# A change to a kernel

A Trainium2 kernel in raw Bass. Each change is traced through the code before it is run; then its result is given, and at the end why.

## The inputs

The reference program's inputs, by name, type and shape:

~~~text
x: float32 [100000, 32]
src: int32 [25000]
dst: int32 [25000]
edge_attr_10: float32 [25000, 10]
edge_attr_3: float32 [25000, 3]
edge_weight: float32 [25000]
L0_gnn_W1: float32 [10, 16]
L0_gnn_W2: float32 [16, 896]
L1_gnn_Wq: float32 [4, 32, 32]
L1_gnn_Wk: float32 [4, 32, 32]
L1_gnn_Wv: float32 [4, 32, 32]
L1_gnn_Wout: float32 [32, 32]
~~~

## The kernel

This version passes the check below. Parts that the changes do not touch are left out, as marked.

~~~python
import numpy as np
import concourse.bass as bass
from concourse import mybir
from contextlib import ExitStack
F32 = mybir.dt.float32
I32 = mybir.dt.int32
BF16 = mybir.dt.bfloat16
F16 = mybir.dt.float16
ALU = mybir.AluOpType
ACT = mybir.ActivationFunctionType
AX = mybir.AxisListType.X
P = 128
FEAT = 32
# ... lines 14 to 23 left out
def build_gnn(nc, x, src, dst, attr10, attr3, weight, W1, W2, Wq, Wk, Wv, Wout, out):
    N = x.shape[0]
    E = src.shape[0]
    GA = 7
    T = -(-E // P)
    T = -(-T // (4 * GA)) * (4 * GA)
    TAIL = E - (P - 1) * T
    NG = T // GA
# ... lines 32 to 36 left out
    NR = 2 * GA
    SLOTS = 6
    UNITS = 5
    KU = SLOTS * VU
    TACT = 3
    NDV = GA - 1
    CH = 7
    NCH = UNITS * GA // CH
    DP = 124
    RPP = N // DP
    DR = -(-RPP // NG)
    ND = NG
    DLAST = RPP - (ND - 1) * DR
    DREM = N - DP * RPP
    assert 0 < TAIL <= T and NG % 2 == 0 and GA % 2 == 1 and NCH % 2 == 1 and T % GA == 0 and 0 < DLAST < DR and DREM <= DP and HEADS == 4
    assert N <= 4 * 25600 and UNITS * GA == CH * NCH
    HALF = T // 2
    CT = 14
    NCHUNK = T // CT
    PAIRS = CT // 2
    HALVES = (range(0, PAIRS // 2), range(PAIRS // 2, PAIRS))
    assert NCHUNK * CT == T and CT % 2 == 0 and HALF <= P and 2 * T <= 512
    NONE_ROW = P * T
# ... lines 60 to 68 stand in the diff
    LEAD1 = 4
    AHEAD = 23
    LEAD2 = 8
    NPS = NCHUNK - C1
    NB = 4
    BW = NB * GA
    NBLK = NG // NB
    assert NBLK * NB == NG
    assert ND == 2 * NP and 1 < NPS < NP - 1
    ctx = ExitStack()
    with ctx:
        def sb(name, shape, dt=F32):
            return ctx.enter_context(nc.sbuf_tensor(name, shape, dt))
        def pb(name, cols=512):
            return ctx.enter_context(nc.psum_tensor(name, [P, cols], F32))
        def sem(name):
            return ctx.enter_context(nc.semaphore(name))
        def part(area, at, *dims, parts=P):
            n = int(np.prod(dims))
            v = area[0:parts, at:at + n]
            names = "abcd"[:len(dims)]
            return v.rearrange(f"p ({' '.join(names)}) -> p {' '.join(names)}", **dict(zip(names, dims))) \
                if len(dims) > 1 else v
# ... lines 92 to 102 left out
        is_last = sb("is_last", [P, T])
        holds = sb("holds", [P, T])
# ... lines 105 to 113 left out
        run = sb("run", [P, T, FEAT])
        agg = sb("agg_or_stacks", [P, T * FEAT])
        h1d_area = sb("h1d_or_products", [P, T * FEAT])
        run_flat = run[:, :, :].rearrange("p t f -> p (t f)")
        aggr = part(agg, 0, T, FEAT)
        h1d = part(h1d_area, 0, T, FEAT)
        at = 0
        stack = part(agg, at, SLOTS * NR * ROW // 2).bitcast(BF16).rearrange("p (n s c) -> p n s c", s=SLOTS, c=VU)
        at += SLOTS * NR * ROW // 2
        stackT = [part(agg, at, UNITS * GA * P // 2, parts=KU).bitcast(BF16).rearrange("c (u e) -> c u e", e=P),
# ... lines 124 to 135 left out
        assert at <= T * FEAT
        hflat = hrow.rearrange("p t u c -> p (t u) c")
        assert ROW * 2 == UNITS * VU
        prod = part(h1d_area, 0, 2 * GA, HID, OG)
        at = 2 * GA * HID * OG
# ... lines 141 to 144 left out
        assert at <= T * FEAT
# ... lines 146 to 160 left out
        at = HEADS * T
# ... lines 162 to 169 left out
        assert at <= 4 * HEADS * T
        at = 0
# ... lines 172 to 181 left out
        assert at <= T * FEAT
# ... lines 183 to 195 left out
        xin = sb("xin", [P, 2, DR, FEAT])
        dcen = sb("dcen", [P, DR, FEAT])
        dsqr = sb("dsqr", [P, DR, FEAT])
        dstat = sb("dstat", [P, 4, DR])
# ... lines 200 to 209 left out
        stat_b = sb("stat_b", [P, 2, 4, GA])
        stat_d = part(late, CT * P // 2, 4, T)
        fixrow = sb("fixrow", [P, FEAT])
        ends = sb("ends", [P, 2, FEAT])
        carry = sb("carry", [P, 2, FEAT])
# ... lines 215 to 219 left out
        first_far = stat_d[:, 0, :]
        last_far = stat_d[:, 1, :]
        at = 0
# ... lines 223 to 236 left out
        src_turned = part(run_flat, at, 2, P, parts=HALF)
# ... lines 238 to 246 left out
        wqkvT = part(run_flat, at, 3, P, parts=FEAT)
        at += 3 * P
        wout = part(run_flat, at, FEAT, parts=FEAT)
        at += FEAT
        gu = part(run_flat, at, 2, P, parts=FEAT)
        at += 2 * P
        assert at <= T * FEAT
        at = 0
        w2s = part(h1d_area, at, HID, OG, parts=SC)
        at += HID * OG
        w2d = part(h1d_area, at, HID, MOUT, parts=VU)
        at += HID * MOUT
        w2e = part(h1d_area, at, HID, MOUT, parts=VU)
        at += HID * MOUT
        w2v = part(h1d_area, at, HID, MOUT, parts=VU)
        at += HID * MOUT
        w2s_rest = part(h1d_area, at, HID, OG, parts=SC)
        at += HID * OG
        w2v_rest = part(h1d_area, at, HID, MOUT, parts=VU)
        at += HID * MOUT
        w2s_part = part(h1d_area, at, 3 * HID * OG // 2, parts=SC).bitcast(BF16).rearrange(
            "p (a j o) -> p a j o", a=3, o=OG)
        at += 3 * HID * OG // 2
        w2v_part = part(h1d_area, at, 3 * HID * MOUT // 2, parts=VU).bitcast(BF16).rearrange(
            "p (a j o) -> p a j o", a=3, o=MOUT)
        at += 3 * HID * MOUT // 2
        zero_row = part(h1d_area, at, FEAT)
        at += FEAT
        assert at <= 2 * GA * HID * OG
        small = pb("small")
        turn = [pb("turnA"), pb("turnB")]
        tens = [pb("tens0", 1024), pb("tens1", 1024)]
# ... lines 279 to 284 stand in the diff
        at += T
        first_run_p = part(sums, at, T)
        at += T
        assert at <= 512
        ysum = part(small, 0, GA, FEAT)
        ytmp = part(small, GA * FEAT, FEAT, GA)
        assert 2 * GA * FEAT <= 512
        s_pad = sem("edge_list_pads_set")
        s_padf = sem("feature_pads_set")
        s_dst = sem("dst_loaded")
        s_src = sem("src_loaded")
        s_prev = sem("dst_before_loaded")
        s_borders = sem("borders_loaded")
        s_feat = sem("edge_features_loaded")
        s_wz = sem("weight_buffers_zeroed")
        s_wl = sem("weights_loaded")
        s_w2p = sem("w2_parts_ready")
        s_w2 = sem("w2_stacks_loaded")
        s_wT = sem("attention_weights_turned")
        s_wTs = sem("turned_weights_on_sbuf")
        s_gps = sem("folded_weights_ready")
        s_gsb = sem("folded_weights_on_sbuf")
        s_gbd = sem("block_weights_loaded")
# ... lines 308 to 385 left out
        s_q = sem("query_ready")
# ... lines 387 to 409 left out
        def cols(ap, g, n=GA):
            return ap[:, g * n:(g + 1) * n]
        def past(g, n):
            return g > n
        def fits(g):
            return g < NG
        def spread(ap, axis, dims):
            full = [slice(None)] * (len(ap.shape) + 1)
            full[axis] = None
            return ap[tuple(full)].to_broadcast(dims)
# ... lines 420 to 427 left out
        def _(sp):
# ... lines 429 to 445 left out
            for place, which in enumerate((0, 0, 1, 1, 2, 0)):
# ... lines 447 to 450 left out
            xrows = x[0:DP * RPP, :].rearrange("(p r) f -> p (r f)", p=DP)
            orows = out[0:DP * RPP, :].rearrange("(p r) f -> p (r f)", p=DP)
            def rows_of(d):
                return DLAST if d == ND - 1 else DR
            def slice_of(rows, d, n):
                return rows[:, d * (DR * FEAT):(d * DR + n) * FEAT]
            def load(d):
                n = rows_of(d)
                if d > 1:
                    sp.wait_ge(s_dout[d % 2], d // 2 * 16)
                sp.dma_start(xin[0:DP, d % 2, 0:n, :].rearrange("p r f -> p (r f)"), slice_of(xrows, d, n)
                             ).then_inc(s_xl[d % 2], 16)
                if n == DLAST:
                    sp.dma_start(xin[0:DREM, d % 2, DLAST, :], x[DP * RPP:N, :]).then_inc(s_xl[d % 2], 16)
            def store(d):
                n = rows_of(d)
                sp.wait_ge(s_ddone, d + 1)
                sp.dma_start(slice_of(orows, d, n), xin[0:DP, d % 2, 0:n, :].rearrange("p r f -> p (r f)")
                             ).then_inc(s_dout[d % 2], 16)
                if n == DLAST:
                    sp.dma_start(out[DP * RPP:N, :], xin[0:DREM, d % 2, DLAST, :]).then_inc(s_dout[d % 2], 16)
            def store_runs(i):
                a, b = MARKS[i] * GA, MARKS[i + 1] * GA
                sp.wait_ge(s_runc, MARKS[i + 1])
                sp.dma_start(rs_rows[:, a:b], run[:, a:b]).then_inc(s_rs, 16)
            load(0)
            load(1)
            sp.wait_ge(s_zero, 1)
            sp.dma_start(rs[NONE_ROW:NONE_ROW + P, :], zero_row).then_inc(s_zeroD, 16)
            sp.wait_ge(s_srcS, 1)
            for a in range(2):
                sp.dma_start(src_cols[a * HALF:(a + 1) * HALF, :], src_turned[:, a, :]).then_inc(s_srcD, 16)
            sp.wait_ge(s_srcD, 32)
            src_flat = src_cols.rearrange("(o t) e -> o (t e)", o=1)
            def spread_src(c):
                rows = src_flat[:, c * (CT * P):(c + 1) * (CT * P)]
                sp.dma_start(vb[:, :], rows.to_broadcast([P, CT * P])).then_inc(s_vb, 16)
            spread_src(0)
            for g, d in SLICE1.items():
                store(d)
                load(d + 2)
                if g in MARKS[1:]:
                    store_runs(MARKS.index(g) - 1)
            store_runs(len(MARKS) - 2)
            for c in range(1, C1 + 1):
                sp.wait_ge(s_S, c)
                spread_src(c)
# ... lines 498 to 503 stand in the diff
                    spread_src(g // 2 + (C1 + 1))
                if g in SLICE2:
                    store(SLICE2[g])
                if g - 2 in SLICE2 and SLICE2[g - 2] + 2 < ND:
                    load(SLICE2[g - 2] + 2)
            sp.wait_ge(s_dout[0], 16 * (ND // 2))
            sp.wait_ge(s_dout[1], 16 * (ND // 2 + 1))
        @block.gpsimd
        def _(pool):
            nc.gpsimd.memset(ident[:], 0.0).then_inc(s_id0, 1)
            nc.gpsimd.iota(row_base[:], [[0, 1]], base=0, channel_multiplier=T).then_inc(s_base, 1)
            nc.gpsimd.iota(no_row_i[:], [[0, 1]], base=NONE_ROW, channel_multiplier=1).then_inc(s_base, 1)
            pool.wait_ge(s_id0, 1)
            nc.gpsimd.affine_select(out=ident[:], in_=ident[:], compare_op=ALU.not_equal, fill=1.0, base=0,
                                    pattern=[[-1, P]], channel_multiplier=1).then_inc(s_id, 1)
            pool.wait_ge(s_id, 1)
            nc.gpsimd.tensor_copy(identb[:], ident[:]).then_inc(s_id, 1)
            def paced(t):
                if t == 10:
                    pool.wait_ge(s_gsb, 1)
                elif t == 11:
                    pool.wait_ge(s_w2p, 1)
                elif t == 12:
                    pool.wait_ge(s_cen, 1)
                elif t == 13:
                    pool.wait_ge(s_h, 1)
                elif t == 14:
                    pool.wait_ge(s_hi, 1)
# ... lines 532 to 539 left out
            for t in range(T):
# ... lines 541 to 544 left out
                for side, idx in enumerate((idx_s, idx_d)):
# ... lines 546 to 558 left out
            for t in range(T):
# ... lines 560 to 567 left out
                nc.gpsimd.indirect_dma_start(
                    aggr[:, t, :], None, rs, bass.IndirectOffsetOnAxis(ap=ridx[:, t:t + 1], axis=0)
                ).then_inc(s_rsg[g % LEAD2], 16)
            pool.wait_ge(s_dout[0], 16 * (ND // 2))
            pool.wait_ge(s_dout[1], 16 * (ND // 2 + 1))
            for t in range(T):
                if t % GA == 0:
                    pool.wait_ge(s_orow, t // GA + 1)
                nc.gpsimd.indirect_dma_start(
                    out, bass.IndirectOffsetOnAxis(ap=sidx[:, t:t + 1], axis=0), aggr[:, t, :], None,
# ... lines 578 to 586 left out
        def _(act):
            act.wait_ge(s_wz, 1)
            loads = []
            def load(dest, source):
                act.dma_start(dest, source).then_inc(s_wl, 16)
                loads.append(1)
            w2_rows = W2.rearrange("j (i u w) -> i u j w", i=7, w=MOUT)
            WA_S, WB_S, WA_G, WB_G, WC, WD, WE = range(7)
            load(w2d, w2_rows[WD])
            load(w2e, w2_rows[WE])
            for rows, plan in ((slice(0, VU), (WA_S, WA_G, WC)), (slice(VU, SC), (WB_S, WB_G, WE))):
                for col, which in enumerate(plan):
                    load(w2s[rows, :, col * MOUT:(col + 1) * MOUT], w2_rows[which])
            for t in range(GA):
                load(w1bd[t * EMB:(t + 1) * EMB, t * HID:(t + 1) * HID], W1)
            for a, w in enumerate((Wq, Wk, Wv)):
                load(wqk[:, a, :], w.rearrange("h f o -> (h f) o"))
            load(wout, Wout)
            assert len(loads) == N_LOADS
# ... lines 606 to 628 left out
            def dense_square(d):
                act.wait_ge(s_dcen, d + 1)
                nc.scalar.activation(dsqr[0:DP], dcen[0:DP], ACT.Square).then_inc(s_dsq, 1)
            def dense_deviation(d):
                act.wait_ge(s_dvar, d + 1)
                nc.scalar.activation(dstat[0:DP, 2, :], dstat[0:DP, 1, :], ACT.Sqrt, bias=eps[0:DP, 0:1],
                                     scale=1.0 / FEAT).then_inc(s_dstd, 1)
            def stage_emb(n):
                nc.scalar.copy(embB[:], cols(emb, n)).then_inc(s_embB, 1)
# ... lines 638 to 646 left out
            def first_parts(n):
                act.wait_ge(s_h, n + 1)
                nc.scalar.copy(stack[:, :, 0:SLOTS:2, :], spread(hflat, 2, [P, UNITS * GA, 3, VU])).then_inc(s_hi, 1)
            def second_parts(n):
                act.wait_ge(s_r1, n + 1)
                nc.scalar.copy(stack[:, :, 1:4:2, :], spread(rest, 2, [P, UNITS * GA, 2, VU])).then_inc(s_mid, 1)
# ... lines 653 to 657 left out
            def multiply(g, b):
# ... lines 659 to 661 left out
                bank = tens[(b + TACT) % 2][:, :].rearrange("p (a c) -> p a c", a=2)
                for j in range(HID):
                    last = nc.scalar.activation(prod[:, 2 * TACT:2 * TACT + 2, j, :], bank[:, :, j * OG:(j + 1) * OG],
                                                ACT.Copy, scale=hid[:, b, TACT, j:j + 1])
                last.then_inc(s_tact, 1)
            def flags(g, b):
                if past(g, 1):
                    act.wait_ge(s_run, g - 1)
                nc.scalar.copy(sameT[:, b, :, 1:], cols(same, g)[:, None, :].to_broadcast([P, FEAT, GA])
                               ).then_inc(s_same, 1)
            def gates(g):
                act.wait_ge(s_vmix, g + 1)
                nc.scalar.activation(gate[:, 0], outs[:, :, 0:VU], ACT.Tanh).then_inc(s_tanh, 1)
            def keep_run(g, b):
                act.wait_ge(s_run, g + 1)
                nc.scalar.copy(cols(run, g), runT[:, b, :, 1:].rearrange("p f t -> p t f")).then_inc(s_runc, 1)
            act.wait_ge(s_flags, 1)
            stage_emb(0)
            square(0)
            deviation(0)
            first_parts(0)
            second_parts(0)
            take_emb(0)
# ... lines 685 to 693 stand in the diff
                if next1:
                    first_parts(g + 1)
                    take_emb(g + 1)
                if past(g, 0):
                    gates(g - 1)
                if next1:
                    second_parts(g + 1)
                if next2:
                    stage_emb(g + 2)
                multiply(g, b)
                if next2:
                    square(g + 2)
                if g in SLICE1:
                    dense_square(SLICE1[g])
                if next1:
                    hidden(g + 1, 1 - b)
                    turned(g + 1, 1 - b, range(2))
                if next2:
                    deviation(g + 2)
                if g in SLICE1:
                    dense_deviation(SLICE1[g])
                if next1:
# ... lines 716 to 722 left out
                    turned(g + 1, 1 - b, range(4, NCH))
            group(0, 0)
            act.wait_ge(s_free0, 1)
            act.wait_ge(s_srcD, 32)
            act.wait_ge(s_gbd, 16 * 8)
            group(0, 1)
            for k in range(1, NP - 1):
                group(k, 0)
                group(k, 1)
            group(NP - 1, 0)
            group(NP - 1, 1)
            gates(NG - 1)
            keep_run(NG - 1, 1)
            def compare(c, pairs):
                of = cols(bias_q, c, CT)
                to = cols(greater, c, CT)
                for i in pairs:
                    act.wait_ge(s_diff, c * PAIRS + (i + 1))
                    bank = (sums, turn[1])[i % 2]
                    for j in range(2):
                        t = 2 * i + j
                        last = nc.scalar.activation(below[:, t % 4], bank[:, j * T:(j + 1) * T], ACT.Sigmoid,
                                                    bias=of[:, t:t + 1], scale=256.0, accum_out=to[:, t:t + 1])
# ... lines 746 to 751 stand in the diff
                nc.scalar.activation(cols(h1d, j, BW), cols(h1d, j, BW), ACT.Relu).then_inc(s_dq, 1)
            dst_square(0)
            dst_square(1)
            def src_square(g, b):
                act.wait_ge(s_bc, g + 1)
                if past(g, 1):
                    act.wait_ge(s_bv, g - 1)
                nc.scalar.activation(q1s[:, b], c1s[:, b], ACT.Square)
                nc.scalar.activation(cols(aggr, g), c1s[:, b], ACT.Relu).then_inc(s_bq, 1)
            def stage_rows(g):
                nc.scalar.copy(rows_blk.rearrange("p (t f) -> p t f", f=FEAT), cols(h1d, g)).then_inc(s_hdB, 1)
            def take_turned(g, b):
                act.wait_ge(s_hdT, g + 1)
                if past(g, 1):
                    act.wait_ge(s_q, g - 1)
                nc.scalar.copy(rowsT[:, b, 0, :], turn[0][:, 0:P])
                nc.scalar.copy(rowsT[0:3 * FEAT, b, 1, :], turn[0][0:3 * FEAT, P:2 * P]).then_inc(s_hdS, 1)
            def group2(k, b, found):
                g = k * 2 + b
                if g % NB == 0 and g // NB + 2 < NBLK:
                    dst_square(g // NB + 2)
                if g in SLICE2:
                    dense_square(SLICE2[g])
                if g in SLICE2:
                    dense_deviation(SLICE2[g])
                if g == NG - 7:
# ... lines 778 to 785 left out
            def dst_deviation():
                act.wait_ge(s_dv, NBLK)
                nc.scalar.activation(stat_d[:, 2, :], stat_d[:, 2, :], ACT.Sqrt, bias=eps[:, 0:1],
# ... lines 789 to 804 left out
            act.wait_ge(s_bv, NG)
            nc.scalar.activation(stat_d[:, 3, :], stat_d[:, 3, :], ACT.Sqrt, bias=eps[:, 0:1],
# ... lines 807 to 809 left out
            def take_weighted(g, b):
# ... lines 811 to 813 left out
                nc.scalar.copy(zT[:, b, 0:4, :].rearrange("c t e -> c (t e)"), tens[b][:, 0:4 * P])
                nc.scalar.copy(zT[:, b, 4:GA, :].rearrange("c t e -> c (t e)"), tens[b][:, 4 * P:GA * P]
                               ).then_inc(s_zS, 1)
            def output_flags(g, b):
                act.wait_ge(s_yfree, g + 1)
                nc.scalar.copy(yflagT[:, b, :, 1:], cols(same, g)[:, None, :].to_broadcast([P, FEAT, GA])
# ... lines 820 to 829 left out
        def _(pe):
# ... lines 831 to 866 left out
            def turn_units(n, b, chunks):
                pe.wait_ge(s_lo, n + 1)
                for c in chunks:
                    if past(n, 0) or c > 1:
                        pe.wait_ge(s_turned, n * NCH + (c - 1))
                    bank = turn[(b + c) % 2][0:KU, :].bitcast(BF16)
                    for i in range(CH):
                        mm = nc.tensor.transpose(bank[:, i * P:(i + 1) * P],
                                                 stack[:, c * CH + i].rearrange("p s c -> p (s c)"), identb[:])
                    mm.then_inc(s_turn, 1)
            def product(g, b, t):
# ... lines 878 to 884 left out
                bank = tens[(b + t) % 2]
                for i, u in enumerate((0, UNITS - 1)):
                    nc.tensor.matmul(bank[:, 0:HID * OG], stackT[b][:, UNITS * t + u, :],
                                     w_s[:, i].rearrange("c j o -> c (j o)"), start=(i == 0), stop=(i == 1))
                vec = bank[:, 512:512 + HID * OG].rearrange("p (j o) -> p j o", o=OG)
# ... lines 890 to 939 left out
            sum_first(NG - 1)
            sum_rest(NG - 1)
            def search(c, pairs):
                pe.wait_ge(s_S, c + 1)
                for i in pairs:
# ... lines 945 to 948 left out
                    bank = (sums, turn[1])[i % 2]
                    for j in range(2):
# ... lines 951 to 953 left out
                        nc.tensor.matmul(bank[:, j * T:(j + 1) * T], of, dhi[:], start=True, stop=False)
                        mm = nc.tensor.matmul(bank[:, j * T:(j + 1) * T], of, dlo[:], start=False, stop=True)
                    mm.then_inc(s_diff, 1)
            def cross(n, done):
                pe.wait_ge(s_ends, done + 1)
                if done == 0:
# ... lines 960 to 962 left out
                pe.wait_ge(s_carT, done + 1)
# ... lines 964 to 966 left out
            pe.wait_ge(s_tanh, NG)
            pe.wait_ge(s_vmix, NG)
# ... lines 969 to 978 left out
            def query(g, b):
# ... lines 980 to 982 left out
                nc.tensor.matmul(tens[b][:, 0:4 * P], rowsT[:, b, 0, :],
                                 gbd[:, :, :].rearrange("p t e -> p (t e)"), start=True, stop=True)
                nc.tensor.matmul(tens[b][:, 4 * P:GA * P], rowsT[0:3 * FEAT, b, 1, :],
                                 gbd[0:3 * FEAT, 0:3, :].rearrange("p t e -> p (t e)"),
                                 start=True, stop=True).then_inc(s_q, 1)
# ... lines 988 to 1008 left out
            def turn_weighted(g, b):
# ... lines 1010 to 1012 left out
                else:
                    pe.wait_ge(s_qfree, NG)
                for t in range(GA):
                    mm = nc.tensor.transpose(tens[b][:, t * P:(t + 1) * P], zbuf[:, b, t, :], ident[:])
# ... lines 1017 to 1040 left out
        def _(dve):
# ... lines 1042 to 1061 left out
            v.memset(dstat[:], 1.0)
# ... lines 1063 to 1077 left out
            v.tensor_reduce(length2, v3, AX, ALU.add).then_inc(s_vsq, 1)
# ... lines 1079 to 1084 left out
            v.tensor_copy(holds[:, 0:T - 1], same[:, 1:T])
            v.memset(holds[:, T - 1:T], 1.0)
            v.tensor_scalar(is_last[:], same[:, 1:T + 1], -1.0, 1.0, ALU.mult, ALU.add)
# ... lines 1088 to 1106 left out
            v.tensor_reduce(row_basef[:, 1:2], first_run[:], AX, ALU.add)
# ... lines 1108 to 1121 left out
            v.reciprocal(length2, length)
            v.drain()
            v.tensor_tensor(unit, unit, spread(length2, 2, [P, T, 3]), ALU.mult)
# ... lines 1125 to 1131 left out
            for which in range(3):
                for whole, left, parts in ((w2s, w2s_rest, w2s_part), (w2v, w2v_rest, w2v_part)):
                    v.tensor_copy(parts[:, which], whole if which == 0 else left)
                v.drain()
                for whole, left, parts in ((w2s, w2s_rest, w2s_part), (w2v, w2v_rest, w2v_part)):
                    if which < 2:
                        v.tensor_tensor(left, whole if which == 0 else left, parts[:, which], ALU.subtract)
                v.drain()
            v.drain().then_inc(s_w2p, 1)
            def row_sums(k, b):
                n = k * 2 + b
                dve.wait_ge(s_gath[n % LEAD1], (n // LEAD1 + 1) * (16 * NR))
                v.tensor_reduce(stat[:, 0, :], cols(xs, n).rearrange("p t s f -> p (t s) f"), AX, ALU.add)
            def centre(n):
                v.scalar_tensor_tensor(cen, cols(xs, n).rearrange("p t s f -> p (t s) f"), float(FEAT),
                                       spread(stat[:, 0, :], 2, [P, NR, FEAT]), ALU.mult, ALU.subtract
                                       ).then_inc(s_cen, 1)
            def variance(n):
                dve.wait_ge(s_sq, n + 1)
                v.tensor_reduce(stat[:, 1, :], sqr, AX, ALU.add).then_inc(s_var, 1)
            def normalize(n):
                dve.wait_ge(s_std, n + 1)
                v.reciprocal(stat[:, 3, :], stat[:, 2, :])
# ... lines 1155 to 1158 left out
                v.tensor_tensor(hrow[:, :, 0, :].rearrange("p t (s u) -> p t s u", s=2), ends_of[:, :, :, 0:MOUT],
                                spread(scale_of, 3, [P, GA, 2, MOUT]), ALU.mult)
# ... lines 1161 to 1165 left out
                v.tensor_tensor(vprod, hrow[:, :, 1:4, :].rearrange("p t k c -> p t c k"),
                                spread(cols(unit, n), 2, [P, GA, VU, 3]), ALU.mult)
                v.drain()
                v.tensor_reduce(hrow[:, :, 4, :], vprod, AX, ALU.add).then_inc(s_h, 1)
            def first_rest(n):
                dve.wait_ge(s_hi, n + 1)
                v.tensor_tensor(rest, hflat, stack[:, :, 0, :], ALU.subtract).then_inc(s_r1, 1)
            def third_part(n):
                dve.wait_ge(s_mid, n + 1)
                v.tensor_tensor(stack[:, :, SLOTS - 1, :], rest, stack[:, :, 1, :], ALU.subtract).then_inc(s_lo, 1)
            def halve_rest(g):
                v.drain()
                dve.wait_ge(s_tact, g + 1)
                v.tensor_tensor(prod[:, 2 * TACT:, 0:HID // 2, :], prod[:, 2 * TACT:, 0:HID // 2, :],
                                prod[:, 2 * TACT:, HID // 2:, :], ALU.add).then_inc(s_half2, 1)
            def halve(g):
                v.drain()
                if past(g, 0):
                    dve.wait_ge(s_sumA, g)
                v.tensor_tensor(first_half, prod[:, 0:2 * TACT, 0:HID // 2, :],
                                prod[:, 0:2 * TACT, HID // 2:, :], ALU.add).then_inc(s_half, 1)
            def multiply(g, b, t):
                dve.wait_ge(s_tens, g * GA + (t + 1))
                if t == 0:
                    dve.wait_ge(s_hid, g + 1)
                v.tensor_tensor(
                    prod[:, 2 * t:2 * t + 2],
# ... lines 1193 to 1214 stand in the diff
                v.tensor_tensor(xin[0:DP, d % 2], xin[0:DP, d % 2], dcen[0:DP], ALU.add).then_inc(s_ddone, 1)
            row_sums(0, 0)
            v.drain()
            centre(0)
            dve.wait_ge(s_prev, 32)
            v.tensor_scalar(dpart, dstf[:], float(N), None, ALU.min)
            v.tensor_copy(dstep, dprev_i)
            v.tensor_copy(first_dst[:], dstf[:, 0:1])
            v.drain()
            v.memset(first_dst[0:1, :], -1.0)
            v.tensor_tensor(dstep, dpart, dstep, ALU.subtract)
            v.drain()
            v.tensor_copy(dstep_i, dstep)
            v.drain()
            v.tensor_scalar(dpart_i, dstep_i, 9, None, ALU.arith_shift_right)
            v.drain()
            v.tensor_copy(dpart, dpart_i)
            v.drain()
            v.tensor_scalar(dhi[:], dpart, 128.0, None, ALU.mult)
            v.scalar_tensor_tensor(dstep, dpart, -512.0, dstep, ALU.mult, ALU.add)
            v.drain()
            v.tensor_scalar(dlo[:], dstep, 0.25, None, ALU.mult)
            v.drain().then_inc(s_free0, 1)
            variance(0)
# ... lines 1239 to 1248 stand in the diff
                                spread(cols(unit, g), 2, [P, GA, MOUT, 3]), ALU.mult)
                v.tensor_copy(msgT[:, :, 0:1], runT[:, 1 - b, :, GA:])
                v.drain()
                v.tensor_tensor(vmix[:], vmix[:], outs[:, :, OG:].rearrange("p t (k w) -> p t w k", k=3), ALU.add
                                ).then_inc(s_vmix, 1)
            def messages(g, b):
                dve.wait_ge(s_tanh, g + 1)
                v.tensor_tensor(gate[:, 1], gate[:, 0], spread(cols(wn, g), 2, [P, GA, VU]), ALU.mult)
                v.drain()
                v.tensor_copy(msgT[:, 0:MOUT, 1:].rearrange("p f t -> p t f"), gate[:, 1, :, 0:MOUT])
                v.tensor_tensor(msgT[:, MOUT:, 1:].rearrange("p (w k) t -> p t w k", k=3), vmix[:],
                                spread(gate[:, 1, :, MOUT:], 3, [P, GA, MOUT, 3]), ALU.mult)
                v.drain()
                dve.wait_ge(s_same, g + 1)
                if past(g, 1):
                    dve.wait_ge(s_runc, g - 1)
                v.tensor_tensor_scan(runT[:, b].rearrange("p f t -> p (f t)"),
                                     sameT[:, b].rearrange("p f t -> p (f t)"),
                                     msgT.rearrange("p f t -> p (f t)"), 0.0, ALU.mult, ALU.add).then_inc(s_run, 1)
            dve.wait_ge(s_w2, 16 * N_STACKS)
            dve.wait_ge(s_zeroD, 16)
            def group(k, b):
                g = k * 2 + b
# ... lines 1272 to 1280 left out
                if g - 1 in SLICE1:
                    dense_scale(SLICE1[g - 1])
                    dense_add(SLICE1[g - 1])
# ... lines 1284 to 1287 left out
                if g in SLICE1:
                    dense_sums(SLICE1[g])
# ... lines 1290 to 1295 left out
                if g in SLICE1:
                    if not past(g, 0):
                        v.drain()
                    dense_centre(SLICE1[g])
# ... lines 1300 to 1307 left out
                if g in SLICE1:
                    dense_variance(SLICE1[g])
# ... lines 1310 to 1317 left out
            halve_rest(NG - 1)
            outputs(NG - 1, 1)
            messages(NG - 1, 1)
            def search_steps(c):
                dve.wait_ge(s_vb, (c + 1) * 16)
                if past(c, 0):
                    dve.wait_ge(s_diff, c * PAIRS)
                else:
                    dve.wait_ge(s_sumA, NG)
                v.tensor_scalar(steps[:], vb[:], first_dst[:, 0:1], None, ALU.is_ge).then_inc(s_S, 1)
            def decode(c):
                dve.wait_ge(s_cnt, (c + 1) * PAIRS)
                above, parts = cols(greater, c, CT), parts_of
                v.tensor_copy(found_i[:], above)
                v.drain()
                v.tensor_copy(found_f[:, 0], found_i[:])
                v.drain()
                v.tensor_tensor(found_f[:, 1], above, found_f[:, 0], ALU.subtract)
                v.scalar_tensor_tensor(found_f[:, 0], parts, float(T), found_f[:, 0], ALU.mult, ALU.subtract)
                v.drain()
                v.tensor_scalar(found_f[:, 1], found_f[:, 1], 0.00124, None, ALU.is_gt)
                v.drain()
                v.scalar_tensor_tensor(found_f[:, 0], found_f[:, 0], no_row[:, 1:2], found_f[:, 1], ALU.add, ALU.mult)
                v.drain()
# ... lines 1342 to 1347 stand in the diff
                    v.memset(endT[0:n, 1, P - 1:P], -FAR)
                f0, f1 = (farT[0:n, 0], farT[0:n, 1]) if far else (flagT[0:n, 0], flagT[0:n, 1])
                k0, k1 = (farT[0:n, 2], farT[0:n, 3]) if far else (keepT[0:n, 0], keepT[0:n, 1])
                op = ALU.add if far else ALU.mult
                v.tensor_tensor(endT[0:n, 0, 1:P], f0[:, 1:P], small[0:n, 0:P - 1], op)
                v.tensor_tensor(endT[0:n, 1, 0:P - 1], f1[:, 0:P - 1], small[0:n, P + 1:2 * P], op)
                v.drain()
                init = -FAR if far else 0.0
                op1 = ALU.max if far else ALU.add
                v.tensor_tensor_scan(carryT[0:n, 0, :], k0, endT[0:n, 0, :], init, op, op1)
                v.tensor_tensor_scan(carryT[0:n, 1, ::-1], k1[:, ::-1], endT[0:n, 1, ::-1], init, op, op1)
                v.drain().then_inc(s_carT, 1)
                dve.wait_ge(s_car, done + 1)
                v.tensor_copy(carry[:, :, 0:n], small[:, 2 * P:2 * P + 2 * FEAT].rearrange(
                    "p (a n) -> p a n", a=2)[:, :, 0:n])
                if far:
                    v.memset(endT[0:n, 0, 0:1], 0.0)
# ... lines 1365 to 1370 stand in the diff
            v.tensor_tensor(fixrow[:], ends[:, 1, :], carry[:, 0, :], ALU.add).then_inc(s_fix, 1)
# ... lines 1372 to 1382 stand in the diff
                    search_steps(2 + f // 10)
# ... lines 1384 to 1426 stand in the diff
                v.tensor_reduce(cols(stat_d[:, 3, :], g), q1s[:, b], AX, ALU.add).then_inc(s_bv, 1)
# ... lines 1428 to 1438 stand in the diff
                    dense_add(SLICE2[g])
                v.drain()
                v.tensor_reduce(cols(score.rearrange("p h t -> p t h"), g), hprod, AX, ALU.add)
                if found and b == 1:
                    decode(k + C1)
                if g == NG - 4:
                    prepare()
            rows_scale, src_scale, both_scale = stat_d[:, 2, :], stat_d[:, 3, :], bias_q
            def prepare():
                dve.wait_ge(s_bd, 1)
                v.reciprocal(rows_scale, rows_scale)
                v.tensor_scalar(first_far, first_run[:], FAR, -FAR, ALU.mult, ALU.add)
                v.tensor_scalar(last_far, last_run[:], FAR, -FAR, ALU.mult, ALU.add)
# ... lines 1452 to 1458 stand in the diff
                group2(k, 0, True)
                group2(k, 1, True)
            for k in range(NPS, NP - 1):
                group2(k, 0, False)
                group2(k, 1, False)
            group2(NP - 1, 0, False)
            group2(NP - 1, 1, False)
            dve.wait_ge(s_bd, 2)
            v.reciprocal(src_scale, src_scale)
            v.drain()
            v.tensor_tensor(both_scale[:], src_scale, rows_scale, ALU.mult)
            v.drain()
            v.tensor_tensor(score, score, spread(both_scale[:], 1, [P, HEADS, T]), ALU.mult)
            v.drain()
            for h in range(HEADS):
                v.tensor_tensor_scan(seg_f[:, h, :], same_far[:, 0:T], score[:, h, :], -FAR, ALU.add, ALU.max)
                v.tensor_tensor_scan(seg_b[:, h, ::-1], same_far[:, T:0:-1], score[:, h, ::-1], -FAR, ALU.add,
                                     ALU.max)
            v.drain()
            v.tensor_copy(ends[:, 0, 0:HEADS], seg_f[:, :, T - 1])
            v.tensor_copy(ends[:, 1, 0:HEADS], seg_b[:, :, 0])
            v.tensor_tensor(seg_m, seg_f, seg_b, ALU.max)
            cross(HEADS, 1, True)
            for a, far_at in ((0, first_far), (1, last_far)):
                for h in range(HEADS):
                    v.scalar_tensor_tensor(seg_m[:, h, :], far_at, carry[:, a, h:h + 1], seg_m[:, h, :], ALU.add, ALU.max)
# ... lines 1485 to 1501 left out
            v.tensor_tensor(seg_m, seg_m, spread(src_scale, 1, [P, HEADS, T]), ALU.mult)
            cross(HEADS, 2, False)
            for a, run_at in ((0, first_run), (1, last_run)):
                for h in range(HEADS):
                    v.scalar_tensor_tensor(seg_b[:, h, :], run_at[:], carry[:, a, h:h + 1], seg_b[:, h, :], ALU.mult,
                                           ALU.add)
                v.drain()
            def weighted(g, b):
                at = slice(g * GA, (g + 1) * GA)
                v.reciprocal(share[:, b], seg_b[:, :, at])
# ... lines 1512 to 1516 left out
                v.tensor_tensor(zbuf[:, b].rearrange("p t (h f) -> p t h f", h=HEADS),
                                spread(cols(aggr, g), 2, [P, GA, HEADS, FEAT]),
                                share[:, b].rearrange("p h t -> p t h")[:, :, :, None]
                                .to_broadcast([P, GA, HEADS, FEAT]), ALU.mult).then_inc(s_z, 1)
            def group3(k, b):
# ... lines 1522 to 1526 left out
                v.tensor_tensor(ysum, cols(h1d, g), spread(cols(rows_scale_p, g), 2, [P, GA, FEAT]), ALU.mult)
# ... lines 1528 to 1532 left out
                v.tensor_tensor(ysum, ysum, cols(x1d, g), ALU.add)
# ... lines 1534 to 1537 left out
                v.tensor_tensor(ytmp, yrowT[:, :, 1:], spread(cols(first_run_p, g), 1, [P, FEAT, GA]), ALU.mult)
                v.drain()
                v.tensor_tensor(yfirst, yfirst, ytmp, ALU.add)
                v.tensor_tensor(cols(aggr, g), yrunT[:, b, :, 1:].rearrange("p f t -> p t f"), ysum,
# ... lines 1542 to 1552 left out
            v.tensor_copy(ends[:, 0, :], yrunT[:, (NG - 1) % 2, :, GA])
            v.tensor_reduce(ends[:, 1, :], yfirst, AX, ALU.add)
# ... lines 1555 to 1559 left out
            v.tensor_tensor(fixrow[:], fixrow[:], carry[:, 0, :], ALU.add).then_inc(s_fix, 1)
# ... lines 1561 to 1577 left out
~~~

## The check

Each version is built for the chip and then run in the instruction-level simulator with its race detector on. The run must end, and the outputs must be finite and agree with the reference within bounds. A version can fail by a data race, a semaphore race, a deadlock, NaN or inf, wrong values, a read of memory that it has not written, or a refusal by the build. The simulator fills memory that was never written with NaN and refuses most reads of bytes that still belong to an earlier tile.

## Change 1, to the kernel above

~~~diff
--- before.py
+++ after.py
@@ -60,9 +60,10 @@
     rs = nc.dram_tensor("run_sums", [P * T + P, FEAT], F32, kind="Internal").ap()
     src_cols = nc.dram_tensor("src_by_columns", [T, P], F32, kind="Internal").ap()
     NP = NG // 2
-    SLICE1 = {g: d for d, g in enumerate(g for g in range(NG) if g % 4 != 3)}
-    SLICE2 = {g: len(SLICE1) + d for d, g in enumerate(g for g in range(NG) if g % 4 == 1)}
-    assert len(SLICE1) + len(SLICE2) == ND
+    SLICE1 = {g: d for d, g in enumerate(g for g in range(-1, NG) if g not in (2, 5, 8, 11, 14, 17, 20, 22, 24, 27))}
+    GAP = (len(SLICE1), len(SLICE1) + 1)
+    SLICE2 = {g: len(SLICE1) + 2 + d for d, g in enumerate(g for g in range(NG) if g % 4 == 1)}
+    assert len(SLICE1) + 2 + len(SLICE2) == ND
     MARKS = (0, 10, 18, NG - 2, NG)
     assert all(m in SLICE1 for m in MARKS[1:-1])
     C1 = 5
@@ -279,6 +280,18 @@
         sums = pb("sums")
         outs = sums[:, 0:GA * OUTS].rearrange("p (t o) -> p t o", o=OUTS)
         parts_of = small[:, 384:384 + CT]
+        at = GA * P
+        dsum_p = [part(bank, at, DR, parts=DP) for bank in tens]
+        at += DR
+        drec_p = [part(bank, at, DR, parts=DP) for bank in tens]
+        at += DR
+        src_sum = [part(bank, at, GA) for bank in tens]
+        at += GA
+        dst_sum = [part(bank, at, BW) for bank in tens]
+        at += BW
+        assert at <= 1024
+        is_last_p = part(tens[0], 0, T)
+        holds_p = part(tens[0], T, T)
         share = part(sums, 0, 2, HEADS, GA)
         at = 2 * HEADS * GA
         rows_scale_p = part(sums, at, T)
@@ -498,6 +511,12 @@
                 if c == 1:
                     sp.wait_ge(s_fixd, 16)
                     sp.dma_start(run[:, :, :], rs_rows).then_inc(s_back, 16)
+                if c == 2:
+                    store(GAP[0])
+                    load(GAP[0] + 2)
+                    store(GAP[1])
+                if c == 3:
+                    load(GAP[1] + 2)
             for g in range(NG):
                 if g % 2 == 0 and g // 2 + C1 < NCHUNK - 1:
                     sp.wait_ge(s_S, g // 2 + (C1 + 1))
@@ -685,9 +704,11 @@
             stage_emb(1)
             hidden(0, 0)
             turned(0, 0, range(2))
+            dense_square(0)
             square(1)
             turned(0, 0, range(2, NCH))
             deviation(1)
+            dense_deviation(0)
             def group(k, b):
                 g = k * 2 + b
                 next1, next2 = fits(g + 1), fits(g + 2)
@@ -746,6 +767,9 @@
                     last.then_inc(s_cnt, 1)
             for c in range(C1):
                 compare(c, range(PAIRS))
+                if c < len(GAP):
+                    dense_square(GAP[c])
+                    dense_deviation(GAP[c])
             def dst_square(j):
                 act.wait_ge(s_dc, j + 1)
                 nc.scalar.activation(cols(run, j, BW), cols(h1d, j, BW), ACT.Square)
@@ -1193,22 +1217,22 @@
                     tens[(b + t) % 2][:, :].rearrange("p (a c) -> p a c", a=2)[:, :, 0:HID * OG].rearrange(
                         "p a (j o) -> p a j o", o=OG),
                     hid[:, b, t, :][:, None, :, None].to_broadcast([P, 2, HID, OG]), ALU.mult).then_inc(s_tfree, 1)
-            def dense_sums(d):
+            def dense_sums(d, dsum=dstat[0:DP, 0, :]):
                 pieces = 1 if d == ND - 1 else 0
                 dve.wait_ge(s_xl[d % 2], (d // 2 + 1 + pieces) * 16)
-                v.tensor_reduce(dstat[0:DP, 0, :], xin[0:DP, d % 2], AX, ALU.add)
-            def dense_centre(d):
+                v.tensor_reduce(dsum, xin[0:DP, d % 2], AX, ALU.add)
+            def dense_centre(d, dsum=dstat[0:DP, 0, :]):
                 v.scalar_tensor_tensor(dcen[0:DP], xin[0:DP, d % 2], float(FEAT),
-                                       spread(dstat[0:DP, 0, :], 2, [DP, DR, FEAT]),
+                                       spread(dsum, 2, [DP, DR, FEAT]),
                                        ALU.mult, ALU.subtract).then_inc(s_dcen, 1)
             def dense_variance(d):
                 dve.wait_ge(s_dsq, d + 1)
                 v.tensor_reduce(dstat[0:DP, 1, :], dsqr[0:DP], AX, ALU.add).then_inc(s_dvar, 1)
-            def dense_scale(d):
+            def dense_scale(d, drec=dstat[0:DP, 3, :]):
                 dve.wait_ge(s_dstd, d + 1)
-                v.reciprocal(dstat[0:DP, 3, :], dstat[0:DP, 2, :])
-                v.drain()
-                v.scalar_tensor_tensor(dcen[0:DP], dcen[0:DP], 0.0, spread(dstat[0:DP, 3, :], 2, [DP, DR, FEAT]),
+                v.reciprocal(drec, dstat[0:DP, 2, :])
+                v.drain()
+                v.scalar_tensor_tensor(dcen[0:DP], dcen[0:DP], 0.0, spread(drec, 2, [DP, DR, FEAT]),
                                        ALU.max, ALU.mult)
             def dense_add(d):
                 v.drain()
@@ -1239,10 +1263,14 @@
             normalize(0)
             first_rest(0)
             third_part(0)
+            dense_sums(0)
+            v.drain()
+            dense_centre(0)
             row_sums(0, 1)
             v.drain()
             centre(1)
             variance(1)
+            dense_variance(0)
             def outputs(g, b):
                 dve.wait_ge(s_sumB, g + 1)
                 v.tensor_tensor(vmix[:], spread(outs[:, :, VU:OG], 3, [P, GA, MOUT, 3]),
@@ -1342,6 +1370,10 @@
                 v.tensor_scalar(cols(ridx, c, CT), found_f[:, 0], no_row[:, 0:1], None, ALU.add).then_inc(s_ridx, 1)
             def cross(n, done, far):
                 v.drain().then_inc(s_ends, 1)
+                if done == 0:
+                    dense_sums(GAP[0])
+                    v.drain()
+                    dense_centre(GAP[0])
                 dve.wait_ge(s_endT, done + 1)
                 if far:
                     v.memset(endT[0:n, 0, 0:1], -FAR)
@@ -1365,6 +1397,8 @@
                     v.memset(endT[0:n, 1, P - 1:P], 0.0)
                 v.drain()
             search_steps(0)
+            v.tensor_copy(is_last_p, is_last[:])
+            v.tensor_copy(holds_p, holds[:])
             v.drain()
             v.tensor_copy(ends[:, 0, :], runT[:, (NG - 1) % 2, :, GA])
             cross(FEAT, 0, False)
@@ -1372,11 +1406,18 @@
             decode(0)
             search_steps(1)
             v.tensor_scalar(same_far[:], same[:], FAR, -FAR, ALU.mult, ALU.add)
+            dense_variance(GAP[0])
+            dense_scale(GAP[0])
+            dense_add(GAP[0])
+            dense_sums(GAP[1])
+            v.drain()
+            dense_centre(GAP[1])
+            dense_variance(GAP[1])
             dve.wait_ge(s_back, 16)
-            v.tensor_tensor(run[:, :, :], run[:, :, :], spread(is_last[:], 2, [P, T, FEAT]), ALU.mult)
+            v.tensor_tensor(run[:, :, :], run[:, :, :], spread(is_last_p, 2, [P, T, FEAT]), ALU.mult)
             v.drain()
             for f in range(FEAT):
-                v.tensor_tensor_scan(run[:, ::-1, f], holds[:, ::-1], run[:, ::-1, f], carry[:, 1, f:f + 1],
+                v.tensor_tensor_scan(run[:, ::-1, f], holds_p[:, ::-1], run[:, ::-1, f], carry[:, 1, f:f + 1],
                                      ALU.mult, ALU.add)
                 if f in (0, 10, 20):
                     decode(1 + f // 10)
@@ -1384,43 +1425,46 @@
             v.drain()
             assert C1 == 5
             x1d = xs[:, :, 1, :]
-            def dst_centre(j):
+            dense_scale(GAP[1])
+            dense_add(GAP[1])
+            def dst_centre(j, total):
                 at = cols(x1d, j, BW)
                 v.tensor_tensor(at, at, cols(run, j, BW), ALU.add)
                 v.drain()
-                v.tensor_reduce(cols(stat_d[:, 0, :], j, BW), at, AX, ALU.add)
+                v.tensor_reduce(total, at, AX, ALU.add)
                 v.drain()
                 v.scalar_tensor_tensor(cols(h1d, j, BW), at, float(FEAT),
-                                       spread(cols(stat_d[:, 0, :], j, BW), 2, [P, BW, FEAT]),
+                                       spread(total, 2, [P, BW, FEAT]),
                                        ALU.mult, ALU.subtract).then_inc(s_dc, 1)
             def dst_variance(j):
                 dve.wait_ge(s_dq, j + 1)
                 v.tensor_reduce(cols(stat_d[:, 2, :], j, BW), cols(run, j, BW), AX, ALU.add).then_inc(s_dv, 1)
-            dst_centre(0)
-            dst_centre(1)
+            dst_centre(0, cols(stat_d[:, 0, :], 0, BW))
+            dst_centre(1, cols(stat_d[:, 0, :], 1, BW))
             decode(4)
             dst_variance(0)
             dst_variance(1)
-            def source_rows(k, b):
+            def source_rows(k, b, total):
                 g = k * 2 + b
                 dve.wait_ge(s_rsg[g % LEAD2], (g // LEAD2 + 1) * (16 * GA))
                 v.tensor_tensor(cols(aggr, g), cols(aggr, g), cols(xs, g)[:, :, 0, :], ALU.add)
                 v.drain()
-                v.tensor_reduce(stat_b[:, b, 0, :], cols(aggr, g), AX, ALU.add)
+                v.tensor_reduce(total, cols(aggr, g), AX, ALU.add)
                 v.drain()
                 v.scalar_tensor_tensor(c1s[:, b], cols(aggr, g), float(FEAT),
-                                       spread(stat_b[:, b, 0, :], 2, [P, GA, FEAT]), ALU.mult,
+                                       spread(total, 2, [P, GA, FEAT]), ALU.mult,
                                        ALU.subtract).then_inc(s_bc, 1)
             def group2(k, b, found):
                 g = k * 2 + b
                 if found and b == 0:
                     search_steps(k + C1)
+                dve.wait_ge(s_q, g + 1)
                 if g in SLICE2:
-                    dense_sums(SLICE2[g])
+                    dense_sums(SLICE2[g], dsum_p[b])
                     v.drain()
-                    dense_centre(SLICE2[g])
+                    dense_centre(SLICE2[g], dsum_p[b])
                 if g % NB == 0 and g // NB + 2 < NBLK:
-                    dst_centre(g // NB + 2)
+                    dst_centre(g // NB + 2, dst_sum[b])
                 if g % NB == 2 and g // NB + 2 < NBLK:
                     dst_variance(g // NB + 2)
                 dve.wait_ge(s_bq, g + 1)
@@ -1428,11 +1472,10 @@
                 if g in SLICE2:
                     dense_variance(SLICE2[g])
                 if fits(g + 1):
-                    source_rows(k + b, 1 - b)
+                    source_rows(k + b, 1 - b, src_sum[b])
                 if g in SLICE2:
-                    dense_scale(SLICE2[g])
-                v.drain()
-                dve.wait_ge(s_q, g + 1)
+                    dense_scale(SLICE2[g], drec_p[b])
+                v.drain()
                 v.tensor_tensor(hprod, tens[b][:, 0:GA * P].rearrange("p (t h f) -> p t h f", t=GA, h=HEADS),
                                 spread(cols(aggr, g), 2, [P, GA, HEADS, FEAT]), ALU.mult).then_inc(s_qfree, 1)
                 if g in SLICE2:
@@ -1452,7 +1495,7 @@
                 v.tensor_copy(first_run_p, first_run[:])
                 v.drain()
                 v.tensor_copy(rows_scale_p, rows_scale)
-            source_rows(0, 0)
+            source_rows(0, 0, stat_b[:, 0, 0, :])
             group2(0, 0, True)
             group2(0, 1, True)
             for k in range(1, NPS):
~~~

### Trace

1. Hunks in order.
- 60: `SLICE1` now starts at key -1 and skips ten groups; new `GAP`; `SLICE2` now counts from `len(SLICE1) + 2`.
- 279: PSUM views `dsum_p`, `drec_p`, `src_sum`, `dst_sum` from column 896 of `tens0`/`tens1`; `is_last_p`, `holds_p` in `tens[0]`.
- 498: on SP, stores of the GAP slices and loads of `GAP[0] + 2` and `GAP[1] + 2` inside the `c` loop (`s_ddone`, `s_dout`, `s_xl`).
- 685: ACT prologue gets `dense_square(0)`, `dense_deviation(0)`.
- 746: ACT does a GAP square and deviation after `compare(0)` and `compare(1)`.
- 1193: the dense helpers take the statistic's place as a parameter.
- 1239: DVE prologue does slice 0.
- 1342, 1365, 1372, 1384: DVE places the GAP work, and reads `is_last_p`, `holds_p`.
- 1384 to 1428: PSUM totals in group2; `s_q` is waited earlier.
- 1452: `source_rows(0, 0, ...)` gets its old `stat_b` place.

2. Slice numbers. The asserts demand `len(SLICE1) + 2 + len(SLICE2) == ND`, with ND = NG. For NG = 28, range(-1, 28) has 29 keys, less 10 gives 19; SLICE2 has 7 keys; 19 + 2 + 7 = 28. So T = 196, NCHUNK = 14, NPS = 9. `MARKS` are 0, 10, 18, 26, 28, and 10, 18, 26 are all kept in SLICE1. SLICE1 holds d = 0 to 18, GAP = (19, 20), and SLICE2 maps 1 to 21 up to 25 to 27. The other NG values that satisfy `2 * T <= 512` would not meet the sum, so 28 is the shape this was written for.

3. Does the moved slice 0 hang the prologue? DVE: `third_part(0)`, then `dense_sums(0)` waits `s_xl[0]` >= 16 from `load(0)`; SP lines 429 to 450 are partly left out. Then `dense_centre(0)` raises `s_dcen` to 1. ACT after `turned(0, 0, range(2))` waits `s_dcen` >= 1 and does the square, then `square(1)`. DVE `centre(1)`, `variance(1)`, `dense_variance(0)` waits `s_dsq` >= 1, which ACT raised before `square(1)`. ACT `dense_deviation(0)` follows `s_dvar` = 1. Group 0 then has `g - 1` = -1 in SLICE1, so it runs `dense_scale(0)` and `dense_add(0)` ahead of `dense_sums(1)`. No cycle here in the printed lines.

4. Middle and last trips of SLICE1. At g = 10, d = 8; its scale and add run in group 11, giving `s_ddone` = 9, and SP `store(8)` waits for 9. At g = 26, d = 18; group 27 does the add, `s_ddone` = 19. SP's last SLICE1 trip issues `store(18)`, `load(20)`, and then the run stores. Slices 19 and 20 are therefore both requested by then.

5. PSUM places. `at` runs from 896 over DR, DR, 7 and 28 columns under `assert at <= 1024`. `is_last_p` and `holds_p` take columns 0 to 391 of `tens[0]`, within its first bank. The copies follow `search_steps(0)`, which waits `s_sumA` >= NG, and `halve_rest(NG - 1)` has waited `s_tact`, so ACT's last product read is over. The readers on DVE take one PSUM input each (`run` lies in SBUF), which meets the limit in the Trainium skill's "PSUM — Partial Sum Buffer" page of one PSUM tensor input per VectorE instruction. Writes are fp32. Query matmuls into `tens[0]` must come after ACT has staged rows of `h1d`, which `dst_centre` makes after the scan loop.

6. GAP on DVE and ACT, first half. In `cross(FEAT, 0, False)` DVE does sums and centre of slice 19 (`s_dcen` = 20). ACT: `compare(0)`, `dense_square(19)`, then `dense_deviation(19)`. DVE after `search_steps(1)` does variance(19), scale(19), add(19): `s_ddone` = 20. Then sums(20) waits `s_xl[0]` >= (10 + 1) * 16 = 176; eleven even loads 0 to 20 make 176. centre(20), and variance(20) waits `s_dsq` >= 21, from ACT after `compare(1)`, whose search has `s_S` >= 2 available. This part proceeds.

7. GAP on SP. At c = 1: wait `s_S` >= 1, `spread_src(1)`, wait `s_fixd`, load `run` back. At c = 2: wait `s_S` >= 2, `spread_src(2)` brings `s_vb` to 48. Then `store(GAP[0])` waits `s_ddone` >= 20, met by step 6. `load(21)` waits `s_dout[1]` >= 160; the odd stores 1 to 19 number ten, so it is met. Then `store(GAP[1])` executes `sp.wait_ge(s_ddone, d + 1)` with d = 20, so it needs 21. Who makes the 21st increment, and when?

8. The only printed increment is the one closing `dense_add`. The calls so far are 19 from SLICE1 plus GAP[0], which is 20. `dense_add(GAP[1])` stands after `assert C1 == 5` and `x1d = xs[:, :, 1, :]`, that is, after the whole `for f in range(FEAT)` loop.

9. What does DVE need to leave that loop? Trip f = 0: the scan, `decode(1)`, then `search_steps(2 + f // 10)` = `search_steps(2)`, waiting `s_vb` >= 48. That is met, and `s_S` becomes 3. Trips 1 to 9 only scan. Trip f = 10: `decode(2)`, then `search_steps(3)`, which waits `s_vb` >= (3 + 1) * 16 = 64.

10. The fourth increment of `s_vb` comes from `spread_src(3)`, issued by SP in trip c = 3 of `for c in range(1, C1 + 1)`. SP is still in trip c = 2, held at `s_ddone` >= 21. No other printed line increments `s_vb`; the later `spread_src` calls come after this loop on the same SP queue. A wait on a sequencer holds everything issued behind it.

11. So SP waits for `dense_add(20)`, which is behind `search_steps(3)` on DVE, which waits for `spread_src(3)`, which is behind SP's wait. The cycle closes whatever the timings are. ACT's `compare(3)` and PE's `search(3)` starve behind it through `s_S`.

12. The remaining places, briefly. `load(22)` at c = 3 would want `s_dout[0]` >= 176, which eleven even stores satisfy. In group2 the early `s_q` wait protects the PSUM statistics from PE's write to the same bank; `tens[b]` columns 896 onward share its second bank. `query`'s own waits (980 to 982) are left out, so nothing is rested on them. `source_rows(k + b, 1 - b, src_sum[b])` runs after group g's `s_q`, and writes the current bank.

13. Weighing: the prologue and the PSUM views close on printed lines, and those left open lie beyond the point of the stall. The cycle between `store(GAP[1])` in trip c = 2 and `search_steps(3)` at f = 10 is certain on every schedule and is met before any group2 work. The forecast is that the run will not end: SP will stand at `s_ddone` = 20 wanting 21, and DVE at `s_vb` = 48 wanting 64.

Verdict before the run: it deadlocks (chance of passing: 3 in 100).

### Result

The version deadlocked.

~~~text
DeadlockException: Deadlock detected!
simulate(): machine quiescent with 18 timeline(s) still parked — deadlock:
  Core 0: DVE waits for SP, SP waits for DVE.
  Core 0: DVE is stuck at I-11952 (EventSemaphore, just before kernel.py:1355): src_spread (Sem191) is 48 and must be >= 64. SP I-199 (DMACopy, kernel.py:500) would add 16, but comes 1 instruction after I-197, where SP is stuck; 10 more instructions would add to it.
  Core 0: SP is stuck at I-197 (DMACopy, kernel.py:481): dense_rows_ready (Sem172) is 20 and must be >= 21. DVE I-11997 (TensorTensor, kernel.py:1239) would add 1, but comes 42 instructions after I-11952, where DVE is stuck; 7 more inst
~~~

## Trying a fix

Steps 7 to 11 found this cycle: SP in `store(GAP[1])` has `s_ddone` 20 of 21, DVE in `search_steps(3)` has `s_vb` 48 of 64. Trip c = 3 would leave `search_steps(4)` short of 80, so the store, and `load(22)` that needs it, go after `spread_src(5)`.

~~~diff
--- before.py
+++ after.py
@@ -515,6 +515,6 @@
                     store(GAP[0])
                     load(GAP[0] + 2)
+                if c == C1:
                     store(GAP[1])
-                if c == 3:
                     load(GAP[1] + 2)
             for g in range(NG):
~~~

`spread_src(3)`, `spread_src(4)` and `spread_src(5)` now precede the wait for 21, so DVE can leave the scan loop and run `dense_add(GAP[1])`. `load(22)` then finds eleven even stores, 176, and `dense_sums(22)` wants it only in group 5. The open risk is group2: `s_q` is now waited before `dst_centre`, and the left-out ACT and PE lines decide whether that forms a cycle the first stall hid. Chance of passing: 81 in 100.

The patched version passed the check.

The run confirms that the `c` loop's feed of `vb` is free once the store stands in trip 5, and that no further fault shows in group2; the patched version was not run on a chip. The patch cures the fault and keeps the GAP slices. It gives up the places of `store(GAP[1])` and `load(GAP[1] + 2)` in trips 2 and 3. Moving `dense_scale(GAP[1])` and `dense_add(GAP[1])` ahead of the scan loop is another place to mend, untried.

## Why change 1 failed

A wait holds what its queue issues behind it, so a wait in a feeding loop may ask only for what the fed engine can give without a later trip. This comes from the code and the message. Before the change, the `c` loop on SP waited only for `s_S` and `s_fixd`, and no dense store stood in it. The Trainium skill's "Debugging Trainium Hangs" page lists an unsatisfiable set of semaphore waits as a usual cause of a kernel hang, so a chip would hang too (not run).

The trace in hindsight. The forecast before the first run was right, and steps 7 to 11 decided it. The counts they rest on hold when recounted: 29 - 10 = 19 slices in `SLICE1`, plus 2 and 7 make 28; `s_vb` after `spread_src(2)` is 3 * 16 = 48. Step 12 rested nothing on the left-out waits of `query`. The doubts about the PSUM statistics and group2, left open there, are not reached by the failing run; the patched version keeps those lines and passes the check, which settles them for the simulator only.

To carry over. When a wait on another engine is placed inside a loop that also feeds that engine, check that the awaited increment does not itself need a later trip of the loop.
